# A change to a kernel

A Trainium2 kernel in raw Bass. Each change is traced through the code before it is run; then its result is given, and at the end why.

## The inputs

The reference program's inputs, by name, type and shape:

~~~text
x: float32 [4, 512, 512]
ctx_2048: float32 [4, 64, 512]
mask_BxS2_ik0: int32 [4, 64]
L0_xattn_Wq: float32 [512, 512]
L0_xattn_bq: float32 [512]
L0_xattn_Wk: float32 [512, 512]
L0_xattn_bk: float32 [512]
L0_xattn_Wv: float32 [512, 512]
L0_xattn_bv: float32 [512]
L0_xattn_Wo: float32 [512, 512]
L0_xattn_bo: float32 [512]
L0_xattn_ln_gamma: float32 [512]
L0_xattn_ln_beta: float32 [512]
L0_xattn_residual_scale: float32 []
L0_ffn_router_w: float32 [8, 512]
L0_ffn_down_w: float32 [8, 16, 512]
L0_ffn_up_w: float32 [8, 512, 16]
~~~

## The kernel

This version passes the check below. Parts that the changes do not touch are left out, as marked.

~~~python
from contextlib import ExitStack
import numpy as np
import concourse.bass as bass
from concourse import mybir
ALU = mybir.AluOpType
ACT = mybir.ActivationFunctionType
AX = mybir.AxisListType
F32 = mybir.dt.float32
F32R = mybir.dt.float32r
I32 = mybir.dt.int32
U8 = mybir.dt.uint8
P = 128
NH = 16
E = 8
EPS = 1e-5
RES_SCALE_MAX = 0.3
CLIP = 50.0
LIM = 10000.0
WARM = 14
FLT_MAX = float(np.finfo(np.float32).max)
FLT_MIN = float(np.finfo(np.float32).tiny)
RING_R = (
    "K0 K1 K2 K3 V0 V1 Q00 Q01 Q02 Q03 S00 S01 S02 S03 S04 S05 S06 S07 Q10 Q11 Q12 Q13 S10 S11 S12 S13 "
    "S14 S15 S16 S17 W00 W01 W02 Q20 W03 Q21 Q22 Q23 W10 W11 W12 W13 S20 S21 S22 S23 Q30 Q31 S24 S25 S26 "
    "S27 Q32 Q33 S30 S31 S32 S33 S34 S35 S36 S37 W20 W21 W22 W23 W30 W31 U00 W32 U01 U02 U03 W33 U10 U11 "
    "U12 U13 U20 U21 U22 U23 U30 U31 U32 U33")
RING_T = (
    "h00 h01 h02 h03 h10 h11 h12 h13 h20 h21 h22 h23 h30 h31 h32 h33 n00 n01 n02 n03 n10 n11 a00 n12 n13 "
    "a01 n20 n21 a10 n22 n23 n30 n31 a11 a20 n32 n33 a21 a30 a31")
RING_V = (
    "m0 s00 s01 v00 v01 v02 v03 s10 s11 v10 v11 v12 v13 f00 f01 s20 v20 v21 s21 v22 v23 f02 s30 s31 v30 "
    "v31 f03 f10 f11 v32 v33 f12 f13 f20 f21 f22 f23 f30 f31 f32 f33")
class Ring:
    def __init__(self, banks, uses, apart={}):
        self.banks = banks
        self.apart = apart
        self.all = uses.split()
    def kind(self, use):
        return self.apart.get(use[0], "")
    def bank(self, use):
        return self.all.index(use) % self.banks
    def count(self, use, every=False):
        kinds = ("", "Q") if every else (self.kind(use),)
        return sum(self.kind(u) in kinds for u in self.all[:self.all.index(use) + 1])
    def freed(self, use):
        at = self.all.index(use) - self.banks
        return None if at < 0 else (self.kind(self.all[at]), self.count(self.all[at]))
def build(nc, x, ctx_t, mask_t, wq_t, bq, wk_t, bk, wv_t, bv, wo_t, bo, gamma, beta, rs, router_t, down_t, up_t, out):
    B, S, H = x.shape
    T = ctx_t.shape[1] // B
    HD = H // NH
    EI = up_t.shape[0]
    EXP_I = EI // E
    KC = H // P
    NT = S // P
    NP = NH // 2
    FW = EI + E
    SCALE = 1.0 / float(np.sqrt(HD))
    EXP_HI = float(np.exp(np.float64(CLIP)))
    EXP_LO = float(np.exp(np.float64(-CLIP)))
    ONE = 1.0 + 1e-8
    assert T * 2 == P and H % P == 0 and S == NT * P and HD == 32 and NT == 4 and EI == P
    ring_r = Ring(4, RING_R, apart={"S": "S", "U": "U", "Q": "Q", "K": "Q"})
    ring_t = Ring(2, RING_T)
    ring_v = Ring(2, RING_V)
    stack = ExitStack()
    with stack:
        def sb(name, shape, dt=F32):
            return stack.enter_context(nc.sbuf_tensor(name, shape, dt))
        def sem(name):
            return stack.enter_context(nc.semaphore(name))
        def split(name, shape):
            return sb(name + "_hi", shape, F32R), sb(name + "_lo", shape, F32R)
        xs = sb("xs", [P, B * NT, H])
        stage = sb("stage", [P, 2 * KC, H])
        wq_raw, probs = stage[:, 0:KC, :], stage[:, :, :]
        wv_raw, wo_raw = xs[:, 2 * NT:2 * NT + KC, :], xs[:, 3 * NT:3 * NT + KC, :]
        wk = sb("wk", [P, KC, H])
        hs = sb("hs", [P, KC, H])
        cen, att = hs, wk
        ctx_sb = stage[:, KC:KC + 2, :].rearrange("p a n -> p (a n)").rearrange("p (k n) -> p k n", k=KC)
        wq_hi, wq_lo = split("wq", [P, KC, H])
        wo_hi, wo_lo = split("wo", [P, KC, H])
        dr_raw = sb("dr_raw", [P, KC, FW])
        dr_flat = dr_raw[:, :, :].rearrange("p k n -> p (k n)")
        ctx_words = KC * B * T // 4
        ctx_notnan, ctx_finite = (
            dr_flat[:, i * ctx_words:(i + 1) * ctx_words].bitcast(U8).rearrange("p (k n) -> p k n", k=KC)
            for i in range(2))
        dr_hl = sb("dr_hl", [P, KC, 2, FW], F32R)
        dr_hi, dr_lo = dr_hl[:, :, 0, :], dr_hl[:, :, 1, :]
        up_hi, up_lo = split("up", [EI, H])
        compare = sb("compare", [P, 4, NT * E * E])
        ctx_clean = compare[:, :, :]
        k_sb = sb("k_sb", [P, KC, B * T])
        v_sb = sb("v_sb", [P, B, 2, P])
        sum_ones = sb("sum_ones", [P, NT, 4, 2 * NT])
        q_sb = sb("q_sb", [P, KC, S])
        hst_hi, hst_lo = split("hst", [P, NT, KC, P])
        attt_hi, attt_lo = split("attt", [P, NT, KC, P])
        x1t_hi, x1t_lo = split("x1t", [P, NT, KC, P])
        hidden = sb("hidden", [P, NT * (EI + FW + EI)])
        hid_tanh = hidden[:, 0:NT * EI].rearrange("p (t n) -> p t n", t=NT)
        hid_lg = hidden[:, NT * EI:NT * (EI + FW)].rearrange("p (t n) -> p t n", t=NT)
        hid, lg = hid_lg[:, :, 0:EI], hid_lg[:, :, EI:FW]
        hid_out = hidden[:, NT * (EI + FW):]
        hidg = hid_out.rearrange("p (t n) -> p t n", t=NT)
        bv_bc, up_raw = hidden[:, 0:H], hidden[:, H:2 * H]
        ctx_lim = hidden[:, 0:KC * B * T].rearrange("p (k n) -> p k n", k=KC)
        hidt_hi, hidt_lo = split("hidt", [EI, NT, P])
        ident = sb("ident", [P, P])
        least = sb("least", [P, E, E])
        ones_k = sb("ones_k", [P, P], F32R)
        ones_f = sb("ones_f", [P, P])
        bo_raw = hid_out[0:33, :]
        bo_hl = sb("bo_hl", [P, H], F32R)
        bo_hi32 = hidt_hi[0:33, :, :].rearrange("p t n -> p (t n)")
        gamma_bc = sb("gamma_bc", [P, H])
        gamma_rs = gamma_bc
        beta_bc = sb("beta_bc", [P, H])
        bq_sb = sb("bq_sb", [P, KC])
        bk_sb = sb("bk_sb", [P, KC])
        rs_raw = sb("rs_raw", [P, 1])
# ... lines 124 to 143 left out
        n_rstd = sb("n_rstd", [P, NT])
        average = sb("average", [P, P])
        rz = sb("rz", [P, 2, P])
        lmax = sb("lmax", [P, NT])
# ... lines 148 to 155 left out
        def banks(name, n):
            return [stack.enter_context(nc.psum_tensor(f"{name}{i}", [P, 512], F32)) for i in range(n)]
        ps_r4 = stack.enter_context(nc.psum_tensor("ps_r", [P, 4 * 512], F32))
        ps_r = [ps_r4[:, 512 * k:512 * (k + 1)] for k in range(4)]
        ps_t, ps_v = banks("ps_t", 2), banks("ps_v", 2)
        x0_in, x0b_in, x1_in, x2_in, x3_in, ctx_in, ctxb_in, wq_in, wk_in, wkb_in, wv_in, wo_in, ffn_in = [
            sem(n) for n in ("x0_in", "x0b_in", "x1_in", "x2_in", "x3_in", "ctx_in", "ctxb_in", "wq_in", "wk_in", "wkb_in", "wv_in", "wo_in",
# ... lines 163 to 189 left out
        n_sq_ok, n_ve_ok, n_rstd_ok, x1t_hi_ok = sem("n_sq_ok"), sem("n_ve_ok"), sem("n_rstd_ok"), sem("x1t_hi_ok")
        w_st_ok, w_mv_ok, wo_mid_ok, bo_mid_ok = sem("w_st_ok"), sem("w_mv_ok"), sem("wo_mid_ok"), sem("bo_mid_ok")
        tanh_ok, cross_ok, lmax_ok, lsub_ok, lexp_ok = (
            sem("tanh_ok"), sem("cross_ok"), sem("lmax_ok"), sem("lsub_ok"), sem("lexp_ok"))
# ... lines 194 to 196 left out
        scratch = nc.dram_tensor("rz_scratch", [2, P, P], F32, kind="Internal").ap()
        block = stack.enter_context(nc.Block())
        def wide(w):
            return w.rearrange("(k p) n -> p k n", p=P)
        x_tiles = x.rearrange("b (t p) h -> p (b t) h", p=P)
        out_tiles = out.rearrange("b (t p) h -> p (b t) h", p=P)
        def rows(v, n):
            return v.rearrange("(a h) -> a h", a=1).broadcast_to([n, H])
        @block.sync
        def _(sp):
# ... lines 207 to 230 left out
            def load(b):
                if b == 2:
                    sp.wait_ge(mm_full, ring_r.count("V1", every=True))
                else:
                    sp.wait_ge(wo_lo_ok, KC)
                sp.dma_start(xs[:, b * NT:(b + 1) * NT, :], x_tiles[:, b * NT:(b + 1) * NT, :]
                             ).then_inc((x2_in, x3_in)[b - 2], 16)
            def spread(b, g):
                sp.wait_ge(v_free, ring_v.count(f"s{b}{g}"))
                if b:
                    sp.wait_ge(spread_ok, 64 * (2 * b + g - 1))
                sp.dma_start(scratch[g, :, :], rz[:, g, :]).then_inc(rz_out, 16)
                if b:
                    sp.wait_ge(attt_lo_ok, KC * (b - 1) + 2 * g + 2)
                sp.wait_ge(rz_out, 16 * (2 * b + g + 1))
                for i in range(4):
                    of_head = scratch[g, HD * i:HD * i + 2 * NT, :].rearrange("(a r) m -> a (r m)", a=1)
                    sp.dma_start(att[HD * i:HD * (i + 1), 2 * g:2 * g + 2, :].rearrange("p j n -> p (j n)"),
                                 of_head.broadcast_to([HD, 2 * S])).then_inc(spread_ok, 16)
            def store(b, t):
                sp.wait_ge(u_free, ring_r.count(f"U{b}{t}"))
                sp.dma_start(out_tiles[:, bass.ds(NT * b + t, 1), :],
                             xs[:, bass.ds(NT * b + t, 1), :]).then_inc(stored, 16)
# ... lines 254 to 281 left out
        def _(pe):
            def passes(dst, pairs, start=True, stop=True, late=()):
                n = len(pairs)
                for i, (w, m) in enumerate(pairs):
                    last = pe.matmul(dst, w, m, start=start and i == 0, stop=stop and i == n - 1)
                return last
            def take(use):
                freed = ring_r.freed(use)
                if freed:
                    pe.wait_ge(mm_freed[freed[0]], freed[1])
                return ring_r.bank(use)
            def take_one(ring, use, free):
                freed = ring.freed(use)
                if freed:
                    pe.wait_ge(free, freed[1])
                return ring.bank(use)
            def transposes(use, src):
                bank = ps_t[take_one(ring_t, use, t_free)]
                for c in range(len(src)):
                    mmi = pe.transpose(bank[:, c * P:(c + 1) * P], src[c], ident[:, :])
                mmi.then_inc(t_full, 1)
            def chunks(buffer, t):
                return [buffer[:, t, c * P:(c + 1) * P] for c in range(KC)]
            def hs_transpose(b, t):
                pe.wait_ge(hs_ok, NT * b + t + 1)
                transposes(f"h{b}{t}", chunks(hs, t))
            def query(b, m):
                k = take(f"Q{b}{m}")
                if m == 0:
                    pe.wait_ge(hst_hi_ok, NT * b + NT)
                cols = slice(m * P, (m + 1) * P)
                first = [(w[:, c, cols], hst_hi[:, :, c, :]) for c in range(KC) for w in (wq_hi, wq_lo)]
                passes(ps_r[k][:, :], first, stop=False)
                if m == 0:
                    pe.wait_ge(t_free, ring_t.count(f"h{b}3"))
                passes(ps_r[k][:, :], [(wq_hi[:, c, cols], hst_lo[:, :, c, :]) for c in range(KC)], start=False
                       ).then_inc(mm_full, 1)
            def keys(c):
                for m in range(KC):
                    bank = ps_r[ring_r.bank(f"K{m}")]
                    mmi = pe.matmul(bank[:, 0:B * T], wk[:, c, m * P:(m + 1) * P], ctx_clean[:, c, :],
                                    start=c == 0, stop=c == KC - 1)
                    if c == KC - 1:
                        mmi.then_inc(mm_full, 1)
            def values(j, half):
                k = take(f"V{j}")
                pe.wait_ge(wv_in, 16)
                mmi = passes(ps_r[k][:, :], [(ctx_clean[:, c, j * P:(j + 1) * P], wv_raw[:, c, :])
                                             for c in (2 * half, 2 * half + 1)], start=half == 0, stop=half == 1)
                if half == 1:
                    mmi.then_inc(mm_full, 1)
            def scores(b, r):
                pe.wait_ge(q_ok, ring_r.count(f"Q{b}{2 * r + 1}"))
                out = [ps_r[take(f"S{b}{4 * r + i}")] for i in range(4)]
                for j in range(2):
                    c = 2 * r + j
                    for i in range(4):
                        rows_in = slice(HD * i, HD * (i + 1))
                        mmi = pe.matmul(out[i][j * T:(j + 1) * T, :], k_sb[rows_in, c, b * T:(b + 1) * T],
                                        q_sb[rows_in, c, :], start=True, stop=True)
                        if j == 1 and i % 2 == 1:
                            mmi.then_inc(s_full, 1)
            def sums(b, g):
                k = take_one(ring_v, f"s{b}{g}", v_free)
                if b == 0:
                    pe.wait_ge(sum_ones_ok, 2 * NT)
                pe.wait_ge(probs_ok, KC * b + 2 * g + 2)
                for n in range(NT):
                    for i in range(4):
                        mmi = pe.matmul(ps_v[k][HD * i:HD * (i + 1), 0:P],
                                        sum_ones[:, n, :, :].rearrange("p a m -> p (a m)"),
                                        probs[:, 4 * g + i, n * P:(n + 1) * P], start=n == 0, stop=n == NT - 1)
                mmi.then_inc(v_full, 1)
            def weigh(b, g):
                bank = [ps_v[take_one(ring_v, f"v{b}{2 * g + j}", v_free)] for j in range(2)]
                if b == 0:
                    pe.wait_ge(mm_free, ring_r.count("V1"))
                for i in range(4):
                    for j in range(2):
                        rows_in = slice(T * j, T * (j + 1))
                        mmi = pe.matmul(bank[j][HD * i:HD * (i + 1), :], v_sb[rows_in, b, g, HD * i:HD * (i + 1)],
                                        probs[rows_in, 4 * g + i, :], start=True, stop=True)
                        if i == 3:
                            mmi.then_inc(v_full, 1)
            def project(b, t):
                if (b, t) == (0, 0):
                    pe.wait_ge(wo_hi_ok, KC)
                    pe.wait_ge(wo_lo_ok, KC)
                    pe.wait_ge(bo_step, 3)
                    pe.wait_ge(ones_ok, 1)
                pe.wait_ge(attt_hi_ok, KC * (b + 1))
                k = take(f"W{b}{t}")
                first = [(ones_k[:, :], bo_hl[:, :])]
                first += [(attt_hi[:, t, c, :], w[:, c, :]) for c in range(KC) for w in (wo_hi, wo_lo)]
                passes(ps_r[k][:, :], first, stop=False)
                pe.wait_ge(attt_lo_ok, KC * (b + 1))
                passes(ps_r[k][:, :], [(attt_lo[:, t, c, :], wo_hi[:, c, :]) for c in range(KC)], start=False
                       ).then_inc(mm_full, 1)
            def x1_transpose(b, t):
                pe.wait_ge(x1_ok, NT * b + t + 1)
                transposes(f"n{b}{t}", chunks(xs, NT * b + t))
            def expert_means():
                k = take_one(ring_v, "m0", v_free)
                pe.wait_ge(average_ok, 1)
                pe.wait_ge(ffn_in, 48)
                passes(ps_v[k][:, 0:FW], [(average[:, :], dr_raw[:, c, :]) for c in range(KC)]).then_inc(v_full, 1)
            def down(b, t):
                if (b, t) == (0, 0):
                    pe.wait_ge(ffn_hi_ok, 2)
                    pe.wait_ge(ffn_lo_ok, 2)
                k = take_one(ring_v, f"f{b}{t}", v_free)
                pe.wait_ge(x1t_hi_ok, NT * b + t + 1)
                both, cross = ps_v[k][:, 0:2 * FW], ps_v[k][:, FW:2 * FW]
                for c in range(KC):
                    pe.matmul(both, x1t_hi[:, t, c, :], dr_hl[:, c, :, :].rearrange("p a n -> p (a n)"),
                              start=c == 0, stop=False)
                pe.wait_ge(t_free, ring_t.count(f"n{b}{t}"))
                for c in range(KC):
                    mmi = pe.matmul(cross, x1t_lo[:, t, c, :], dr_hi[:, c, :], start=False, stop=c == KC - 1)
                mmi.then_inc(v_full, 1)
            def hid_transpose(b, j):
                pe.wait_ge(hidg_ok, 2 * b + j + 1)
                transposes(f"a{b}{j}", [hidg[:, 2 * j + i, :] for i in range(2)])
            def up(b, t):
                j = t // 2
                if t % 2 == 0:
                    pe.wait_ge(hidt_hi_ok, 2 * b + j + 1)
                k = take(f"U{b}{t}")
                passes(ps_r[k][:, :], [(hidt_hi[:, t, :], up_hi[:, :]), (hidt_hi[:, t, :], up_lo[:, :])], stop=False)
                if t % 2 == 0:
                    pe.wait_ge(t_free, ring_t.count(f"a{b}{j}"))
                passes(ps_r[k][:, :], [(hidt_lo[:, t, :], up_hi[:, :])], start=False).then_inc(u_full, 1)
            pe.wait_ge(average_ok, 1)
            for _ in range(WARM):
                pe.matmul(ps_r[3][:, 0:P], average[:, :], average[:, :], start=True, stop=True)
            for c in range(KC):
                pe.wait_ge(ctx_ok, c + 1)
                pe.wait_ge(wk_in if c < 2 else wkb_in, 16)
                keys(c)
            values(0, 0)
            values(0, 1)
            pe.wait_ge(ident_ok, 1)
            hs_transpose(0, 0)
            hs_transpose(0, 1)
            values(1, 0)
            hs_transpose(0, 2)
            hs_transpose(0, 3)
            values(1, 1)
            pe.wait_ge(wq_hi_ok, KC)
            pe.wait_ge(wq_lo_ok, KC)
            query(0, 0)
            query(0, 1)
            expert_means()
            query(0, 2)
            query(0, 3)
            hs_transpose(1, 0)
            scores(0, 0)
            hs_transpose(1, 1)
            hs_transpose(1, 2)
            scores(0, 1)
            sums(0, 0)
            hs_transpose(1, 3)
            query(1, 0)
            query(1, 1)
            query(1, 2)
            query(1, 3)
            sums(0, 1)
            hs_transpose(2, 0)
            weigh(0, 0)
            scores(1, 0)
            hs_transpose(2, 1)
            hs_transpose(2, 2)
            weigh(0, 1)
            scores(1, 1)
            hs_transpose(2, 3)
            sums(1, 0)
            project(0, 0)
            project(0, 1)
            project(0, 2)
            sums(1, 1)
            query(2, 0)
            project(0, 3)
            query(2, 1)
            weigh(1, 0)
            query(2, 2)
            weigh(1, 1)
            query(2, 3)
            hs_transpose(3, 0)
            hs_transpose(3, 1)
            project(1, 0)
            project(1, 1)
            hs_transpose(3, 2)
            project(1, 2)
            hs_transpose(3, 3)
            project(1, 3)
            x1_transpose(0, 0)
            x1_transpose(0, 1)
            down(0, 0)
            x1_transpose(0, 2)
            scores(2, 0)
            down(0, 1)
            query(3, 0)
            sums(2, 0)
            query(3, 1)
            weigh(2, 0)
            scores(2, 1)
            x1_transpose(0, 3)
            query(3, 2)
            sums(2, 1)
            query(3, 3)
            weigh(2, 1)
            scores(3, 0)
            x1_transpose(1, 0)
            x1_transpose(1, 1)
            scores(3, 1)
            down(0, 2)
            sums(3, 0)
            project(2, 0)
            project(2, 1)
            project(2, 2)
            sums(3, 1)
            project(2, 3)
            weigh(3, 0)
            hid_transpose(0, 0)
            x1_transpose(1, 2)
            down(0, 3)
            down(1, 0)
            down(1, 1)
            weigh(3, 1)
            project(3, 0)
            project(3, 1)
            x1_transpose(1, 3)
            hid_transpose(0, 1)
            down(1, 2)
            down(1, 3)
            x1_transpose(2, 0)
            up(0, 0)
            project(3, 2)
            up(0, 1)
            x1_transpose(2, 1)
            hid_transpose(1, 0)
            down(2, 0)
            up(0, 2)
            x1_transpose(2, 2)
            down(2, 1)
            x1_transpose(2, 3)
            x1_transpose(3, 0)
            x1_transpose(3, 1)
            up(0, 3)
            project(3, 3)
            hid_transpose(1, 1)
            down(2, 2)
            down(2, 3)
            up(1, 0)
            up(1, 1)
            hid_transpose(2, 0)
            down(3, 0)
            down(3, 1)
            up(1, 2)
            x1_transpose(3, 2)
            up(1, 3)
            x1_transpose(3, 3)
            hid_transpose(2, 1)
            down(3, 2)
            down(3, 3)
            up(2, 0)
            up(2, 1)
            hid_transpose(3, 0)
            up(2, 2)
            up(2, 3)
            hid_transpose(3, 1)
            up(3, 0)
            up(3, 1)
            up(3, 2)
            up(3, 3)
        @block.scalar
        def _(act):
            def hi(use, dst, done):
                act.wait_ge(t_full, ring_t.count(use))
                c = dst.shape[1]
                act.copy(dst, ps_t[ring_t.bank(use)][:, 0:c * P].rearrange("p (c n) -> p c n", c=c)
                         ).then_inc(done, 1)
            def hs_norm(b, t):
                if b == 0:
                    act.wait_ge(ln_rstd_ok, 3 * (t // 2) + 3)
                else:
                    act.wait_ge(ln_rstd_ok, 6 + 3 * b)
                    act.wait_ge(t_full, ring_t.count(f"h{b - 1}{t}"))
                if b == 3:
                    act.wait_ge(n_sq_ok, t + 1)
                tile = NT * b + t
                act.activation(hs[:, t, :], xs[:, bass.ds(tile, 1), :], ACT.Identity,
                               bias=ln_bias[:, bass.ds(tile, 1)], scale=ln_rstd[:, bass.ds(tile, 1)]
                               ).then_inc(hs_ok, 1)
            def query_out(b, m):
                act.wait_ge(mm_full, ring_r.count(f"Q{b}{m}", every=True))
                act.activation(q_sb[:, m, :], ps_r[ring_r.bank(f"Q{b}{m}")][:, :], ACT.Identity,
                               bias=bq_sb[:, m:m + 1]).then_inc(q_ok, 1)
            def key_out(m):
                act.wait_ge(mm_full, ring_r.count(f"K{m}", every=True))
                act.activation(k_sb[:, m, :], ps_r[ring_r.bank(f"K{m}")][:, 0:B * T], ACT.Identity,
                               bias=bk_sb[:, m:m + 1]).then_inc(q_ok, 1)
            def exp_scores(b, c):
                k = ring_r.bank(f"S{b}{2 * c}")
                act.wait_ge(s_full, KC * b + c + 1)
                act.activation(probs[:, 2 * c:2 * c + 2, :],
                               ps_r4[:, 512 * k:512 * (k + 2)].rearrange("p (c n) -> p c n", c=2), ACT.Exp, scale=SCALE
                               ).then_inc(exp_ok, 2)
            def hs_hi(b, t):
                hi(f"h{b}{t}", hst_hi[:, t, :, :], hst_hi_ok)
            def att_hi(b, c):
                act.wait_ge(v_free, ring_v.count(f"v{b}{c}"))
                act.copy(attt_hi[:, :, c, :], att[:, c, :].rearrange("p (t n) -> p t n", t=NT)).then_inc(attt_hi_ok, 1)
            def x1_hi(b, t):
                hi(f"n{b}{t}", x1t_hi[:, t, :, :], x1t_hi_ok)
            def hid_hi(b, j):
                hi(f"a{b}{j}", hidt_hi[:, 2 * j:2 * j + 2, :], hidt_hi_ok)
            def hidden_tanh(b, j):
                act.wait_ge(v_free, ring_v.count(f"f{b}{2 * j + 1}"))
                act.activation(hid_tanh[:, 2 * j:2 * j + 2, :], hid[:, 2 * j:2 * j + 2, :], ACT.Tanh, scale=0.5
                               ).then_inc(tanh_ok, 1)
            def exp_logits(b, j):
                act.wait_ge(lsub_ok, 2 * b + j + 1)
                act.activation(lexp[:, 2 * j:2 * j + 2, :], lsub[:, 2 * j:2 * j + 2, :], ACT.Exp).then_inc(lexp_ok, 1)
            def cross(b, t):
                act.wait_ge(v_full, ring_v.count(f"f{b}{t}"))
                act.wait_ge(n_rstd_ok, NT * b + t + 1)
                act.activation(hid_lg[:, t, :], ps_v[ring_v.bank(f"f{b}{t}")][:, FW:2 * FW], ACT.Identity,
                               scale=n_rstd[:, t:t + 1]).then_inc(cross_ok, 1)
            def projected_squares(b, t):
                n = NT * b + t + 1
                act.wait_ge(mm_full, ring_r.count(f"W{b}{t}", every=True))
                if b:
                    act.wait_ge(d_ve_ok, n - NT)
                    act.wait_ge(n_sq_ok, n - NT)
                act.activation(cen[:, t, :], ps_r[ring_r.bank(f"W{b}{t}")][:, :], ACT.Square,
                               accum_out=d_sq[:, t:t + 1]).then_inc(d_sq_ok, 1)
            def x1_squares(b, t):
                n = NT * b + t + 1
                act.wait_ge(x1_ok, n)
                if b:
                    act.wait_ge(n_ve_ok, n - NT)
                act.activation(cen[:, t, :], xs[:, bass.ds(NT * b + t, 1), :], ACT.Square, bias=n_sum[:, t:t + 1],
                               scale=-float(H), accum_out=n_sq[:, t:t + 1]).then_inc(n_sq_ok, 1)
            def up_high():
                act.wait_ge(ffn_in, 48)
                act.copy(up_hi[:, :], up_raw[:, :]).then_inc(ffn_hi_ok, 1)
            def experts_high():
                act.wait_ge(v_free, ring_v.count("m0"))
                act.copy(dr_hi[:, :, :], dr_raw[:, :, :]).then_inc(ffn_hi_ok, 1)
            def wo_high(c):
                act.wait_ge(wo_mid_ok, c + 1)
                act.copy(wo_hi[:, c, :], wo_raw[:, c, :]).then_inc(wo_hi_ok, 1)
# ... lines 635 to 718 left out
            projected_squares(1, 2)
            x1_hi(0, 0)
            x1_hi(0, 1)
            projected_squares(1, 3)
            cross(0, 0)
            x1_hi(0, 2)
            exp_scores(2, 0)
            exp_scores(2, 1)
# ... lines 727 to 731 left out
            exp_scores(2, 3)
            x1_hi(0, 3)
            att_hi(2, 0)
            att_hi(2, 1)
# ... lines 736 to 740 left out
            exp_scores(3, 1)
            x1_hi(1, 0)
            att_hi(2, 2)
            att_hi(2, 3)
            exp_scores(3, 2)
            exp_scores(3, 3)
            cross(0, 2)
            x1_hi(1, 1)
            x1_squares(1, 1)
            projected_squares(2, 0)
            x1_squares(1, 2)
            projected_squares(2, 1)
            projected_squares(2, 2)
            att_hi(3, 0)
            att_hi(3, 1)
            cross(0, 3)
            x1_hi(1, 2)
            hidden_tanh(0, 1)
            exp_logits(0, 1)
            cross(1, 0)
            cross(1, 1)
            hid_hi(0, 0)
            x1_squares(1, 3)
            projected_squares(2, 3)
            hidden_tanh(1, 0)
            exp_logits(1, 0)
            att_hi(3, 2)
            att_hi(3, 3)
            x1_squares(2, 0)
            projected_squares(3, 0)
            x1_squares(2, 1)
            x1_hi(1, 3)
            hid_hi(0, 1)
            cross(1, 2)
            projected_squares(3, 1)
            cross(1, 3)
            x1_hi(2, 0)
            hidden_tanh(1, 1)
            exp_logits(1, 1)
            x1_squares(2, 2)
            x1_squares(2, 3)
            projected_squares(3, 2)
            x1_hi(2, 1)
            hid_hi(1, 0)
            cross(2, 0)
            x1_hi(2, 2)
            cross(2, 1)
            x1_hi(2, 3)
            hidden_tanh(2, 0)
            exp_logits(2, 0)
            x1_hi(3, 0)
            x1_squares(3, 0)
            x1_squares(3, 1)
            x1_hi(3, 1)
            projected_squares(3, 3)
            hid_hi(1, 1)
            cross(2, 2)
            cross(2, 3)
            hidden_tanh(2, 1)
            exp_logits(2, 1)
            x1_squares(3, 2)
            cross(3, 0)
            x1_squares(3, 3)
            cross(3, 1)
            hid_hi(2, 0)
            hidden_tanh(3, 0)
            x1_hi(3, 2)
            exp_logits(3, 0)
            x1_hi(3, 3)
            hid_hi(2, 1)
            cross(3, 2)
            cross(3, 3)
            hidden_tanh(3, 1)
            exp_logits(3, 1)
            hid_hi(3, 0)
            hid_hi(3, 1)
        @block.vector
        def _(dve):
            def hold(semaphore, value):
                dve.wait_ge(semaphore, value)
                dve.nop(nofuse=True)
            def ln_stats(tiles):
                for t in tiles:
                    dve.bn_stats(ln_st[:, t, :], xs[:, t, :]).then_inc(ln_st_ok, 1)
                for t in tiles:
                    dve.wait_ge(ln_st_ok, t + 1)
                    dve.bn_aggr(ln_mv[:, t, :], ln_st[:, t, :]).then_inc(ln_mv_ok, 1)
            def lo(use, dst, hi_part, hi_ok, n):
                dve.wait_ge(hi_ok, n)
                c = dst.shape[1]
                src = ps_t[ring_t.bank(use)][:, 0:c * P].rearrange("p (c n) -> p c n", c=c)
                dve.tensor_tensor(dst, src, hi_part.bitcast(F32), ALU.subtract).then_inc(t_free, 1)
            def hs_lo(b, t):
                lo(f"h{b}{t}", hst_lo[:, t, :, :], hst_hi[:, t, :, :], hst_hi_ok, NT * b + t + 1)
            def x1_lo(b, t):
                lo(f"n{b}{t}", x1t_lo[:, t, :, :], x1t_hi[:, t, :, :], x1t_hi_ok, NT * b + t + 1)
            def hid_lo(b, j):
                ts = slice(2 * j, 2 * j + 2)
                lo(f"a{b}{j}", hidt_lo[:, ts, :], hidt_hi[:, ts, :], hidt_hi_ok, 2 * b + j + 1)
            def value_blocks(j):
                bank = ps_r[ring_r.bank(f"V{j}")]
                dve.wait_ge(mm_full, ring_r.count(f"V{j}", every=True))
                dve.wait_ge(bv_in, 16)
                for i in range(2):
                    for s in range(2):
                        rows_in, rows_out = slice(i * T, (i + 1) * T), slice(s * T, (s + 1) * T)
                        src = bank[rows_in, :].rearrange("p (g s m) -> p g s m", g=2, s=2)[:, :, s, :]
                        bias = bv_bc[rows_in, :].rearrange("p (g s m) -> p g s m", g=2, s=2)[:, :, s, :]
                        final = (i, s) == (1, 1)
                        if final:
                            dve.wait_ge(v_ok, 3 * (j + 1))
                        dve.tensor_tensor(v_sb[rows_out, 2 * j + i, :, :], src, bias, ALU.add
                                          ).then_inc(mm_free if final else v_ok, 1)
            def centre_experts():
                dve.wait_ge(v_full, ring_v.count("m0"))
                dve.tensor_tensor(dr_raw[:, :, :], dr_raw[:, :, :],
                                  ps_v[ring_v.bank("m0")][:, 0:FW].unsqueeze(1).broadcast_to([P, KC, FW]),
                                  ALU.subtract).then_inc(v_free, 1)
            def clip(b, c):
                ps = slice(2 * c, 2 * c + 2)
                dve.wait_ge(exp_ok, NP * b + 2 * c + 2)
                dve.tensor_scalar(probs[:, ps, :], probs[:, ps, :], EXP_LO, exp_max[:, b:b + 1], ALU.max, ALU.min
                                  ).then_inc(probs_ok, 1)
            def reciprocals(b, g):
                dve.wait_ge(v_full, ring_v.count(f"s{b}{g}"))
                dve.reciprocal(rz[:, g, :], ps_v[ring_v.bank(f"s{b}{g}")][:, 0:P]).then_inc(v_free, 1)
            def product(b, c):
                dve.wait_ge(spread_ok, 64 * (2 * b + c // 2 + 1))
                dve.wait_ge(v_full, ring_v.count(f"v{b}{c}"))
                dve.tensor_tensor(att[:, c, :], ps_v[ring_v.bank(f"v{b}{c}")][:, :], att[:, c, :], ALU.mult
                                  ).then_inc(v_free, 1)
            def scaled(b, t):
                n, bank = NT * b + t + 1, ps_r[ring_r.bank(f"W{b}{t}")]
                if (b, t) == (0, 0):
                    dve.wait_ge(rs_step, 4)
                dve.wait_ge(d_sq_ok, n)
                dve.tensor_tensor(cen[:, t, :], bank[:, :], gamma_rs[:, :], ALU.mult).then_inc(mm_free, 1)
            def residual(b, t):
                n, x_tile = NT * b + t + 1, xs[:, NT * b + t, :]
                dve.wait_ge(xb_ok, n)
                dve.wait_ge(mm_free, ring_r.count(f"W{b}{t}"))
                dve.wait_ge(d_rstd_ok, n)
                dve.scalar_tensor_tensor(x_tile, cen[:, t, :], d_rstd[:, t:t + 1], x_tile, ALU.mult, ALU.add,
                                         accum_out=n_sum[:, t:t + 1]).then_inc(x1_ok, 1)
            def add_cross(b, t):
                dve.wait_ge(cross_ok, NT * b + t + 1)
                dve.scalar_tensor_tensor(hid_lg[:, t, :], ps_v[ring_v.bank(f"f{b}{t}")][:, 0:FW], n_rstd[:, t:t + 1],
                                         hid_lg[:, t, :], ALU.mult, ALU.add).then_inc(v_free, 1)
            def largest(b, j):
                n, ts = 2 * b + j + 1, slice(2 * j, 2 * j + 2)
                dve.wait_ge(v_free, ring_v.count(f"f{b}{2 * j + 1}"))
                dve.tensor_reduce(lmax[:, ts], lg[:, ts, :], AX.X, ALU.max).then_inc(lmax_ok, 1)
                dve.wait_ge(lmax_ok, n)
                dve.tensor_tensor(lsub[:, ts, :], lg[:, ts, :], lmax[:, ts].unsqueeze(2).broadcast_to([P, 2, E]),
                                  ALU.subtract).then_inc(lsub_ok, 1)
            def gating(b, j):
                n, ts = 2 * b + j + 1, slice(2 * j, 2 * j + 2)
                dve.wait_ge(tanh_ok, n)
                dve.scalar_tensor_tensor(hid[:, ts, :], hid_tanh[:, ts, :], 1.0, hid[:, ts, :], ALU.add, ALU.mult
                                         ).then_inc(hid_ok, 1)
                dve.wait_ge(diff_ok, n)
                dve.tensor_tensor(beats[:, ts, :, :], diff[:, ts, :, :],
                                  least[:, :, :].unsqueeze(1).broadcast_to([P, 2, E, E]), ALU.is_gt
                                  ).then_inc(beats_ok, 1)
                dve.wait_ge(lexp_ok, n)
                dve.tensor_reduce(lsum[:, ts], lexp[:, ts, :], AX.X, ALU.add).then_inc(lsum_ok, 1)
                dve.wait_ge(beats_ok, n)
                dve.tensor_reduce(rank[:, ts, :], beats[:, ts, :, :], AX.X, ALU.add).then_inc(rank_ok, 1)
                dve.wait_ge(lsum_ok, n)
                dve.reciprocal(lrec[:, ts], lsum[:, ts]).then_inc(lrec_ok, 1)
                dve.wait_ge(rank_ok, n)
                dve.scalar_tensor_tensor(kept[:, ts, :], rank[:, ts, :], 1.5, lexp[:, ts, :], ALU.is_lt, ALU.mult
                                         ).then_inc(kept_ok, 1)
                dve.wait_ge(kept_ok, n)
                dve.wait_ge(lrec_ok, n)
                dve.scalar_tensor_tensor(gate[:, ts, :], kept[:, ts, :], 0.5,
                                         lrec[:, ts].unsqueeze(2).broadcast_to([P, 2, E]), ALU.mult, ALU.mult
                                         ).then_inc(gate_ok, 1)
                dve.wait_ge(gate_ok, n)
                dve.wait_ge(hid_ok, n)
                dve.tensor_tensor(hidg[:, ts, :].rearrange("p t (e i) -> p t e i", e=E),
                                  hid[:, ts, :].rearrange("p t (e i) -> p t e i", e=E),
                                  gate[:, ts, :].unsqueeze(3).broadcast_to([P, 2, E, EXP_I]), ALU.mult
                                  ).then_inc(hidg_ok, 1)
            def finish(b, t):
                dve.wait_ge(u_full, ring_r.count(f"U{b}{t}"))
                xt = xs[:, NT * b + t, :]
                dve.tensor_tensor(xt, ps_r[ring_r.bank(f"U{b}{t}")][:, :], xt, ALU.add).then_inc(u_free, 1)
            def batch_stats(b):
                dve.wait_ge((x1_in, x2_in, x3_in)[b - 1], 16)
                ln_stats(range(b * NT, (b + 1) * NT))
            def centre_wo(c):
                if c == 0:
                    dve.wait_ge(wo_in, 16)
                dve.bn_stats(w_st[:, c, :], wo_raw[:, c, :]).then_inc(w_st_ok, 1)
                hold(w_st_ok, c + 1)
                dve.bn_aggr(w_mv[:, c, :], w_st[:, c, :]).then_inc(w_mv_ok, 1)
                dve.wait_ge(w_mv_ok, c + 1)
                dve.tensor_scalar(wo_raw[:, c, :], wo_raw[:, c, :], w_mv[:, c, 0:1], None, ALU.subtract
                                  ).then_inc(wo_mid_ok, 1)
            def scale_gamma():
                dve.wait_ge(gamma_in, 16)
                dve.tensor_scalar(gamma_rs[:, :], gamma_bc[:, :], rs_sb[:, :], None, ALU.mult).then_inc(rs_step, 1)
            dve.memset(act_first[:, :], 0.0).then_inc(rs_step, 1)
            def wq_low(c):
                dve.wait_ge(wq_hi_ok, c + 1)
                dve.tensor_tensor(wq_lo[:, c, :], wq_raw[:, c, :], wq_hi[:, c, :].bitcast(F32), ALU.subtract
                                  ).then_inc(wq_lo_ok, 1)
            def clean(c):
                n = 4 * c
                dve.tensor_scalar(ctx_finite[:, c, :], ctx_sb[:, c, :], 0.0, 0.0, ALU.mult, ALU.is_equal
                                  ).then_inc(ctx_part, 1)
                dve.tensor_scalar(ctx_lim[:, c, :], ctx_sb[:, c, :], -LIM, LIM, ALU.max, ALU.min
                                  ).then_inc(ctx_part, 1)
                dve.tensor_tensor(ctx_notnan[:, c, :], ctx_sb[:, c, :], ctx_sb[:, c, :], ALU.is_equal
                                  ).then_inc(ctx_part, 1)
                dve.wait_ge(ctx_part, n + 3)
                dve.copy_predicated(ctx_clean[:, c, :], ctx_notnan[:, c, :], ctx_lim[:, c, :]).then_inc(ctx_part, 1)
                dve.wait_ge(ctx_part, n + 4)
                dve.copy_predicated(ctx_clean[:, c, :], ctx_finite[:, c, :], ctx_sb[:, c, :]).then_inc(ctx_ok, 1)
# ... lines 961 to 971 left out
            dve.wait_ge(mask_in, 32)
            dve.tensor_scalar(attend[:, :], mask_sb[:, :], 0.5, None, ALU.is_gt).then_inc(mask_step, 1)
            dve.wait_ge(mask_step, 1)
            dve.tensor_scalar(exp_max[:, :], attend[:, :], EXP_HI - EXP_LO, EXP_LO, ALU.mult, ALU.add
# ... lines 976 to 983 left out
            dve.wait_ge(bo_mid_ok, 2)
            dve.tensor_scalar(bo_raw[:, :], bo_raw[:, :], w_mv[0:33, KC, 0:1], None, ALU.subtract
                              ).then_inc(bo_mid_ok, 1)
            dve.wait_ge(bo_mid_ok, 3)
# ... lines 988 to 1086 left out
            scaled(2, 1)
            reciprocals(3, 1)
            scaled(2, 2)
            product(3, 0)
            product(3, 1)
            add_cross(0, 3)
            largest(0, 1)
            residual(1, 3)
            gating(0, 1)
            add_cross(1, 0)
            add_cross(1, 1)
            largest(1, 0)
            product(3, 2)
            product(3, 3)
            residual(2, 0)
            gating(1, 0)
            residual(2, 1)
            hid_lo(0, 0)
            x1_lo(1, 2)
            scaled(2, 3)
            scaled(3, 0)
            x1_lo(1, 3)
            add_cross(1, 2)
            residual(2, 2)
            add_cross(1, 3)
            largest(1, 1)
            residual(2, 3)
            gating(1, 1)
            hid_lo(0, 1)
            x1_lo(2, 0)
            scaled(3, 1)
            x1_lo(2, 1)
            hid_lo(1, 0)
            add_cross(2, 0)
            residual(3, 0)
            x1_lo(2, 2)
            add_cross(2, 1)
            largest(2, 0)
            x1_lo(2, 3)
            gating(2, 0)
            residual(3, 1)
            scaled(3, 2)
            x1_lo(3, 0)
            x1_lo(3, 1)
            finish(0, 0)
            finish(0, 1)
            finish(0, 2)
            finish(0, 3)
            scaled(3, 3)
            add_cross(2, 2)
            residual(3, 2)
            add_cross(2, 3)
            largest(2, 1)
            residual(3, 3)
            gating(2, 1)
            hid_lo(1, 1)
            add_cross(3, 0)
            add_cross(3, 1)
            largest(3, 0)
            finish(1, 0)
            gating(3, 0)
            finish(1, 1)
            hid_lo(2, 0)
            x1_lo(3, 2)
            finish(1, 2)
            x1_lo(3, 3)
            finish(1, 3)
            add_cross(3, 2)
            hid_lo(2, 1)
            add_cross(3, 3)
            largest(3, 1)
            finish(2, 0)
            gating(3, 1)
            finish(2, 1)
            hid_lo(3, 0)
            finish(2, 2)
            finish(2, 3)
            hid_lo(3, 1)
            finish(3, 0)
            finish(3, 1)
            finish(3, 2)
            finish(3, 3)
        @block.gpsimd
        def _(pool):
            def ln_power(i, first, last):
                some = slice(first, last)
                pool.wait_ge(ln_mv_ok, last)
                pool.tensor_scalar(ln_ve[:, some], ln_mv[:, some, 1], 1.0, EPS, ALU.mult, ALU.add).then_inc(ln_ve_ok, 1)
                pool.wait_ge(ln_ve_ok, i + 1)
                pool.tensor_tensor(ln_rstd[:, some], ln_ve[:, some], minus_half[:, some], ALU.pow
                                   ).then_inc(ln_rstd_ok, 1)
                pool.wait_ge(ln_rstd_ok, 3 * i + 1)
                pool.tensor_tensor(ln_bias[:, some], ln_mv[:, some, 0], ln_rstd[:, some], ALU.mult
                                   ).then_inc(ln_rstd_ok, 1)
                pool.wait_ge(ln_rstd_ok, 3 * i + 2)
                pool.tensor_scalar(ln_bias[:, some], ln_bias[:, some], -1.0, 0.0, ALU.mult, ALU.add
                                   ).then_inc(ln_rstd_ok, 1)
            def add_beta(b, t):
                if (b, t) == (0, 0):
                    pool.wait_ge(beta_in, 16)
                pool.wait_ge(hs_ok, NT * b + t + 1)
                xt = xs[:, NT * b + t, :]
                pool.tensor_tensor(xt, xt, beta_bc[:, :], ALU.add).then_inc(xb_ok, 1)
            def att_lo(b, c):
                pool.wait_ge(attt_hi_ok, KC * b + c + 1)
                pool.tensor_tensor(attt_lo[:, :, c, :], att[:, c, :].rearrange("p (t n) -> p t n", t=NT),
                                   attt_hi[:, :, c, :].bitcast(F32), ALU.subtract).then_inc(attt_lo_ok, 1)
            def residual_powers(b, t):
                n = NT * b + t + 1
                if (b, t) == (0, 0):
                    pool.wait_ge(rs_step, 3)
                pool.wait_ge(d_sq_ok, n)
                pool.tensor_scalar(d_ve[:, t:t + 1], d_sq[:, t:t + 1], rs_sq[:, :], EPS, ALU.mult, ALU.add
                                   ).then_inc(d_ve_ok, 1)
                pool.wait_ge(d_ve_ok, n)
                pool.tensor_tensor(d_rstd[:, t:t + 1], d_ve[:, t:t + 1], minus_half[:, 0:1], ALU.pow
                                   ).then_inc(d_rstd_ok, 1)
            def x1_powers(b, t):
                n = NT * b + t + 1
                pool.wait_ge(n_sq_ok, n)
                pool.tensor_scalar(n_ve[:, t:t + 1], n_sq[:, t:t + 1], 1.0 / float(H) ** 3, EPS, ALU.mult, ALU.add
                                   ).then_inc(n_ve_ok, 1)
                pool.wait_ge(n_ve_ok, n)
                pool.tensor_tensor(n_rstd[:, t:t + 1], n_ve[:, t:t + 1], minus_half[:, 0:1], ALU.pow
                                   ).then_inc(n_rstd_ok, 1)
            def rivals(b, j):
                ts = slice(2 * j, 2 * j + 2)
                mine = lg[:, ts, :].unsqueeze(3).broadcast_to([P, 2, E, E])
                other = lg[:, ts, :].unsqueeze(2).broadcast_to([P, 2, E, E])
                pool.wait_ge(v_free, ring_v.count(f"f{b}{2 * j + 1}"))
                pool.tensor_tensor(diff[:, ts, :, :], other, mine, ALU.subtract).then_inc(diff_ok, 1)
            def batch_power(b):
                ln_power(b + 1, b * NT, (b + 1) * NT)
            def wo_low(c):
                pool.wait_ge(wo_hi_ok, c + 1)
                pool.tensor_tensor(wo_lo[:, c, :], wo_raw[:, c, :], wo_hi[:, c, :].bitcast(F32), ALU.subtract
                                   ).then_inc(wo_lo_ok, 1)
            def up_low():
                pool.wait_ge(ffn_hi_ok, 1)
                pool.tensor_tensor(up_lo[:, :], up_raw[:, :], up_hi[:, :].bitcast(F32), ALU.subtract
                                   ).then_inc(ffn_lo_ok, 1)
            def experts_low():
                pool.wait_ge(ffn_hi_ok, 2)
                pool.tensor_tensor(dr_lo[:, :, :], dr_raw[:, :, :], dr_hi[:, :, :].bitcast(F32), ALU.subtract
                                   ).then_inc(ffn_lo_ok, 1)
            pool.memset(average[:, :], 1.0 / H).then_inc(average_ok, 1)
            pool.memset(ctx_clean[:, :, :], 0.0).then_inc(zeroed, 1)
            pool.memset(ident[:, :], 0.0).then_inc(zeroed, 1)
# ... lines 1235 to 1336 left out
def _transposed(a):
    return np.ascontiguousarray(np.swapaxes(a, -1, -2))
def kernel(x, ctx_2048, mask_BxS2_ik0, L0_xattn_Wq, L0_xattn_bq, L0_xattn_Wk, L0_xattn_bk, L0_xattn_Wv, L0_xattn_bv,
           L0_xattn_Wo, L0_xattn_bo, L0_xattn_ln_gamma, L0_xattn_ln_beta, L0_xattn_residual_scale, L0_ffn_router_w,
# ... lines 1341 to 1344 left out
    H = x.shape[-1]
# ... lines 1346 to 1365 left out
    args = [nc.dram_tensor(n, v.shape, mybir.dt.from_np(v.dtype), kind="ExternalInput").ap() for n, v in arrays.items()]
    args.append(nc.dram_tensor("out", x.shape, mybir.dt.float32, kind="ExternalOutput").ap())
    build(nc, *args)
    r = run_bass_kernel_spmd(nc, [arrays], core_ids=[0])
    return r.results[0]["out"]
~~~

## The check

Each version is built for the chip and then run in the instruction-level simulator with its race detector on. The run must end, and the outputs must be finite and agree with the reference within bounds. A version can fail by a data race, a semaphore race, a deadlock, NaN or inf, wrong values, a read of memory that it has not written, or a refusal by the build. The simulator fills memory that was never written with NaN and refuses most reads of bytes that still belong to an earlier tile.

## Change 1, to the kernel above

~~~diff
--- before.py
+++ after.py
@@ -411,6 +411,8 @@
                 if t % 2 == 0:
                     pe.wait_ge(t_free, ring_t.count(f"a{b}{j}"))
                 passes(ps_r[k][:, :], [(hidt_lo[:, t, :], up_hi[:, :])], start=False).then_inc(u_full, 1)
+            def warm(i):
+                pe.matmul(ps_v[0][:, 3 * P:4 * P], average[:, :], average[:, :], start=True, stop=True)
             pe.wait_ge(average_ok, 1)
             for _ in range(WARM):
                 pe.matmul(ps_r[3][:, 0:P], average[:, :], average[:, :], start=True, stop=True)
@@ -537,9 +539,21 @@
             hid_transpose(2, 0)
             down(3, 0)
             down(3, 1)
+            warm(0)
+            warm(1)
+            warm(2)
+            warm(3)
+            warm(4)
+            warm(5)
+            warm(6)
+            warm(7)
+            warm(8)
             up(1, 2)
             x1_transpose(3, 2)
             up(1, 3)
+            warm(9)
+            warm(10)
+            warm(11)
             x1_transpose(3, 3)
             hid_transpose(2, 1)
             down(3, 2)
~~~

### Trace

1. The hunks in order:
 - Hunk 1 adds `warm(i)`. It is one PE matmul into `ps_v[0][:, 3 * P:4 * P]`, with `average` as both operands and `start=True, stop=True`. It has no wait and no increment, and `i` is unused.
 - Hunk 2 adds `warm(0)` to `warm(8)` on PE between `down(3, 1)` and `up(1, 2)`.
 - Hunk 2 also adds `warm(9)` to `warm(11)` between `up(1, 3)` and `x1_transpose(3, 3)`.
 - Touched: PSUM bank `ps_v[0]`, columns 384 to 511, all 128 partitions, plus reads of `average`. No semaphore count moves.

2. Legality of the operands. `average` is `sb("average", [P, P])`, F32, 128 by 128. The output is 128 partitions by 128 fp32 columns, 512 bytes starting at byte 1536 of a 2048-byte bank, so it ends exactly at the bank's end. The existing loop issues `pe.matmul(ps_r[3][:, 0:P], average[:, :], average[:, :], start=True, stop=True)` with the same operand shapes and types. Shape and memory raise no objection.

3. Who writes `average` before the read? `pool.memset(average[:, :], 1.0 / H).then_inc(average_ok, 1)` does, and PE passes `pe.wait_ge(average_ok, 1)` before its first matmul. The new matmuls come later in that same PE stream. No later write of `average` is printed; parts of the gpsimd and vector blocks are left out. The read is initialised.

4. Which use owns `ps_v[0]` at `warm(0)`? `ring_v` has 2 banks, and bank is position modulo 2. Counting `RING_V` from 0:
 - m0 0, s00 1, s01 2, v00 to v03 3 to 6, s10 7, s11 8, v10 to v13 9 to 12, f00 13, f01 14.
 - s20 15, v20 16, v21 17, s21 18, v22 19, v23 20, f02 21, s30 22, s31 23.
 - v30 24, v31 25, f03 26, f10 27, f11 28, v32 29, v33 30, f12 31, f13 32.
 - f20 33, f21 34, f22 35, f23 36, f30 37, f31 38, f32 39, f33 40.
 
 So f30 is in bank 1, f31 in bank 0, f32 in bank 1 and f33 in bank 0. The call immediately ahead of `warm(0)`, `down(3, 1)`, has just filled bank 0.

5. Does `warm` overwrite f31's bytes? `FW = EI + E` is 128 + 8 = 136, and `down` writes `ps_v[k][:, 0:2 * FW]`, columns 0 to 271. `warm` writes 384 to 511. The columns are disjoint, so f31's data is not overwritten.

6. Does `start=True` spoil an open accumulation? The Trainium skill's PSUM page says a first matmul clears the written bits of the whole bank over its quadrants, not the data. PE matmuls complete in program order, and f31's last one carried `stop=c == KC - 1` before `warm(0)`. The next accumulation in bank 0 is `down(3, 3)`, whose first matmul has `start=c == 0` and lies after `warm(11)`. No partial sum is open across any warm matmul, so the values survive this part.

7. Older readers of bank 0. The last use touching columns 384 to 511 is v33, at position 30, read by `product(3, 3)` over `[:, :]`. f13 at position 32 frees from position 30: `down(1, 3)` takes it with `pe.wait_ge(free, freed[1])` at count 31, and `product`'s `.then_inc(v_free, 1)` supplies that. The full-bank read is therefore ordered before every warm matmul.

8. Are f31's own readers ordered against `warm`? There are two:
 - ACT: `act.wait_ge(v_full, ring_v.count(f"f{b}{t}"))` at count 39, then a read of `ps_v[0][:, 136:272]` in `cross(3, 1)`.
 - DVE: `dve.wait_ge(cross_ok, 16 - 2)`, that is 4·3 + 1 + 1 = 14, then a read of `ps_v[0][:, 0:136]` in `add_cross(3, 1)`, followed by `.then_inc(v_free, 1)`.
 
 The count 39 of `v_full` is raised by the last matmul of `down(3, 1)`, before `warm(0)`. The ACT read may start as soon as that increment lands, while nine 128-column matmuls write the same bank. `warm` carries neither a wait on `v_free` at 39 nor an increment that a reader waits on.

9. Could another wait order them indirectly, with the readers after `warm(8)`? ACT runs `x1_squares(3, 2)`, `cross(3, 0)`, `x1_squares(3, 3)`, `cross(3, 1)`.
 - `x1_squares(3, 3)` waits `x1_ok` 16, from `residual(3, 3)`. That needs `scaled(3, 3)`, which rests on `project(3, 3)`, issued on PE before `down(2, 2)`, well ahead of the warm calls.
 - DVE has `gating(2, 1)`, `hid_lo(1, 1)`, `add_cross(3, 0)`, `add_cross(3, 1)`. `hid_lo(1, 1)` rests on `hid_transpose(1, 1)`, also earlier on PE.
 - The first PE increment after the warm calls is `u_full` from `up(1, 2)`, used by `finish(1, 2)`, later than `add_cross(3, 1)` on DVE.
 
 Nothing pushes the readers behind `warm(8)`.

10. The other direction: is `warm` behind the readers? For `warm(0)` to `warm(8)` there is no PE wait after `down(3, 1)`. For `warm(9)` to `warm(11)`:
 - `up(1, 2)` frees U03, so it needs `finish(0, 3)`.
 - `up(1, 3)` frees W33, so it needs `scaled(3, 3)`.
 - `x1_transpose(3, 2)` waits `x1_ok` 15, `residual(3, 2)`, and its slot frees n23 two places after... checking `RING_T`'s tail `n30 n31 a11 a20 n32 n33 a21`: n32 frees a11, so it needs `hid_lo(1, 1)`.
 
 All of these precede `add_cross(3, 1)` in the DVE order. That corrects any thought that the later three are safe: they too are unordered with it.

11. Does a different address in the bank help? The PSUM page says no: TensorE writing a bank and quadrant while ScalarE or VectorE reads it collides even at disjoint columns, and the hardware does not arbitrate. `warm` and both reads cover all four quadrants. The kernel's own design separates engines by bank: `add_cross` waits on `cross_ok` although its columns differ from `cross`'s.

12. Waits and deadlock. The new calls wait on nothing and increment nothing, so every count stays as it was, and `down(3, 3)` still takes bank 0 through `v_free` at 39. No hang and no semaphore race follows.

13. Weighing. Values, initialisation, bounds and counts close. What remains is a PE write to bank `ps_v[0]` unordered with `cross(3, 1)` and `add_cross(3, 1)` reading that bank, for all twelve calls. Actual overlap in time depends on how late ACT reaches `cross(3, 1)`, but no semaphore excludes it. The forecast is a PSUM bank conflict reported as a data race; a pass would need the collision to be judged by bytes or to be missed in time.

Verdict before the run: it fails with a data race (chance of passing: 20 in 100).

### Result

The version failed with a data race.

~~~text
PsumBankConflict: PSUM bank conflict (core 0): Activation READ(ps_v0) and the earlier PE WRITE(ps_v0) both use PSUM bank 6, partitions 0-31, and nothing orders them: the earlier instruction is PE instruction #967 and engine Activation is only synchronized with PE instructions through #958.
Prior Instruction I-1445 :  PE Matmult out=[dt.float32@ps_v0_set+384:[[512, 128], [1, 128]]] in=[dt.float32@average_set:[[128, 128], [1, 128]], dt.float32@average_set:[[128, 128], [1, 128]]] start_tensor_calc=True stop_tensor_calc=True tile_size=(128, 128) tile_position=(0, 0) 
Current Instruction I-1954 : ACT Activation wait:S[n_rstd_ok]>=14 out=[dt.float32@hidden_set+648:[[1568, 128], [1, 136]]] in=[dt.float32@ps_v0_set+136:[[512, 128], [1, 136]], 0, dt.float32@n_rstd_set+1:[[4, 128], [1, 1]], 0] func=ActivationFunctionType.Identity  update:S[cross_ok]++1
~~~

## Trying a fix

Steps 8 and 11 found it: the PE write at `ps_v0` +384 is `warm`; the Activation read at +136, waiting `n_rstd_ok` 14, is `cross(3, 1)`. Every `warm` needs a bank whose readers have finished. U12's and U20's next banks add no later release than PE already awaits.

~~~diff
--- before.py
+++ after.py
@@ -413,5 +413,6 @@
                 passes(ps_r[k][:, :], [(hidt_lo[:, t, :], up_hi[:, :])], start=False).then_inc(u_full, 1)
             def warm(i):
-                pe.matmul(ps_v[0][:, 3 * P:4 * P], average[:, :], average[:, :], start=True, stop=True)
+                k = take("U12" if i < 9 else "U20")
+                pe.matmul(ps_r[k][:, 0:P], average[:, :], average[:, :], start=True, stop=True)
             pe.wait_ge(average_ok, 1)
             for _ in range(WARM):
~~~

`take` waits for `finish(0, 3)` before `warm(0)` and for `finish(1, 0)` before `warm(9)`, the only readers of U03 and U10. The later `up` calls restart the banks. A deadlock is the new risk, but `up(1, 2)` needs the first wait anyway, and `x1_transpose(3, 3)` already needs `hid_lo(2, 0)`, which follows `finish(1, 0)` on DVE. No count changes, so a pass is expected. Chance of passing: 94 in 100.

The patched version passed the check.

The pass confirms that the reported conflict is gone. The patched version was not run on a chip. All twelve calls stay, so the patch cures the fault. `warm(9)` to `warm(11)` now start only after `finish(1, 0)`. That `take` waits on what `finish` raises rests on the left-out definition of `mm_freed`, so it is likely. The code printed shows no other place to mend.

## Why change 1 failed

The rule is in the message and on the Trainium skill's PSUM page: TensorE writing and ScalarE reading one bank and quadrant conflict even at disjoint columns. Before the change, `take` or `take_one` made a ring use's first write to a bank wait for the release of the use that held it; `warm` passed neither.

Results on a chip can be harmed: the page says the hardware does not arbitrate, raises `PSUM_COLLISION`, and readers mostly get wrong data. It depends on overlap in time (not run).

The trace in hindsight. The forecast before the first run was right. Steps 8 to 11 decided it.

Step 11 gives a false reason: "`add_cross` waits on `cross_ok` although its columns differ from `cross`'s". That wait is needed anyway, because `add_cross` reads `hid_lg[:, t, :]`, which `cross` writes. The bank rule in the same step stands on the skill page.

The recounts hold: f31 at 38, v33 at 30, f13 at 32, U12 after U03, U13 after W33, n32 after a11. The result settles step 13's doubt: the check judges by bank and by ordering. The pair with `add_cross(3, 1)` and the pairs with `warm(9)` to `warm(11)` were not reported, and the patched version moves all twelve writes off `ps_v[0]`.

Step 8's "as soon as that increment lands" is too strong, because `cross(3, 1)` also waits for `n_rstd_ok` at 14, and step 9 does not trace that wait. `x1_powers` raises it in the gpsimd block, whose order of calls is left out; the message confirms that it does not order the pair.

To carry over. When filler matmuls are added to PE, find which ring use holds the chosen PSUM bank and check that every ScalarE and VectorE access to the quadrants written there is ordered before the write, or after it where the write leaves the bytes they need intact. Unused columns of the bank do not separate them.
